# A change to a kernel

A Trainium2 kernel in raw Bass. Each change is traced through the code before it is run; then its result is given, and at the end why.

## The inputs

From the reference program:

~~~python
kernel_name = 'mk_early_fusion_d2_tok_img1024_r4_685913'
~~~

The reference program's inputs, by name, type and shape:

~~~text
x: float32 [16, 3, 96, 96]
txt: float32 [16, 128, 256]
L0_tok_cls_token: float32 [1, 1, 256]
L0_tok_cls_pos_embedding: float32 [1, 1, 256]
L0_tok_ln1_g: float32 [768]
L0_tok_ln1_b: float32 [768]
L0_tok_W: float32 [768, 256]
L0_tok_bias: float32 [256]
L0_tok_ln2_g: float32 [256]
L0_tok_ln2_b: float32 [256]
L0_attn_W_in: float32 [256, 560]
L0_attn_b_in: float32 [560]
L0_attn_A_log: float32 [16]
L0_attn_W_out: float32 [256, 256]
L0_attn_b_out: float32 [256]
L0_ffn_macro_w: float32 [256, 4]
L0_ffn_micro_w: float32 [4, 256, 2]
L0_ffn_gate_w: float32 [8, 256, 512]
L0_ffn_up_w: float32 [8, 256, 512]
L0_ffn_down_w: float32 [8, 512, 256]
L1_attn_Wq: float32 [256, 256]
L1_attn_bq: float32 [256]
L1_attn_Wk: float32 [256, 256]
L1_attn_bk: float32 [256]
L1_attn_Wv: float32 [256, 256]
L1_attn_bv: float32 [256]
L1_attn_Wf: float32 [256, 256]
L1_attn_bf: float32 [256]
L1_ffn_w1: float32 [4, 256, 1024]
L1_ffn_b1: float32 [4, 1024]
L1_ffn_w2: float32 [4, 1024, 256]
L1_ffn_b2: float32 [4, 256]
L1_ffn_wr: float32 [256, 4]
L1_ffn_br: float32 [4]
~~~

## The kernel

This version passes the check below. Parts that the changes do not touch are left out, as marked.

~~~python
from contextlib import ExitStack
import numpy as np
import concourse.bass as bass
from concourse import mybir
F32 = mybir.dt.float32
BF16 = mybir.dt.bfloat16
F16 = mybir.dt.float16
I32 = mybir.dt.int32
U32 = mybir.dt.uint32
ALU = mybir.AluOpType
ACT = mybir.ActivationFunctionType
AX = mybir.AxisListType.X
AXS = [mybir.AxisListType.X, mybir.AxisListType.XY]
P = 128
BATCH, TEXT, D = 16, 128, 256
GRID, PATCH, CH = 6, 16, 3
IMG = GRID * GRID + 1
SEQ = IMG + TEXT
PDIM = PATCH * PATCH * CH
PC = PDIM // P
KC = D // P
PER = 3
IT = -(-BATCH // PER)
IROWS = PER * IMG
IPAD = 112
LAST = BATCH - PER * (IT - 1)
NT = BATCH + IT
# ... lines 28 to 32 left out
G0, E0, F0 = 4, 2, 512
SLOT0 = (BATCH * SEQ + G0 * (P - 1)) // P
W0N = 2 * KC * F0 + (F0 // P) * D
E1, F1, TOPK = 4, 1024, 2
SLOT1 = (TOPK * BATCH * SEQ + E1 * (P - 1)) // P
# ... lines 38 to 47 stand in the diff
SCALE = float(D) ** -0.5
NATT = 4 * KC * D + 3 * SEQ + P + SEQ
NSM1 = 4 * KC + (F1 // P) * E1 + E1 + D
# ... lines 51 to 54 left out
class Region:
    def __init__(self, t, words, at=0):
        self.t, self.words, self.at = t, words, at
    def take(self, shape, dt=F32):
        n = int(np.prod(shape))
        words = n if dt not in (BF16, F16) else ceil_even(n) // 2
        assert self.at + words <= self.words, (self.at, words, self.words)
        ap = self.t[:, self.at:self.at + words]
        self.at += ceil_even(words)
        if dt != F32:
            ap = ap.bitcast(dt)
        if len(shape) == 1:
            return ap
        names = "abcdef"[:len(shape)]
        kw = {c: s for c, s in zip(names[1:], shape[1:])}
        return ap.rearrange(f"p ({' '.join(names)}) -> p {' '.join(names)}", **kw)
class Chain:
    def __init__(self, eng, sem):
        self.eng, self.sem, self.n, self.loop = eng, sem, 0, None
    def link(self, ins):
        ins.then_inc(self.sem, 1)
        if self.loop is None:
            self.n += 1
            self.eng.wait_ge(self.sem, self.n)
        else:
            self.loop[1] += 1
            self.eng.wait_ge(self.sem, self.loop[0] * self.loop[2] + (self.n + self.loop[1]))
# ... lines 82 to 110 left out
def batch_cols(view, t, rows):
# ... lines 112 to 114 left out
    part = view[:, :, bass.ds((t - BATCH) * (PER * SEQ), PER * SEQ)]
# ... lines 116 to 120 left out
def build(nc, txt, patches, wtok, cols, rows_a, consts, pe_table, wsmall, w0, wattn, rows_f, w1, wsmall1,
          b1rows, out, stop=99):
    with ExitStack() as ctx:
        def sb(name, shape, dt=F32):
            return ctx.enter_context(nc.sbuf_tensor(name, shape, dt))
        def sem(name):
            return ctx.enter_context(nc.semaphore(name))
        h = sb("h", [P, NT, D])
        XW, YW = G0 * E0 * W0N, 16900
        X = sb("X", [P, XW])
        Y = sb("Y", [P, YW])
        stage = sb("stage", [P, 2, CW])
        cst = sb("cst", [P, NCST])
# ... lines 134 to 138 left out
        stats = sb("stats", [P, NT, 2, 6])
# ... lines 140 to 144 left out
        rb = sb("rb", [P, 12, NT])
        rc = sb("rc", [P, 12, NT])
        oh = sb("oh", [P, TOPK, 4, NT])
        ohb = sb("ohb", [P, 4, NT], BF16)
        raf = ra.rearrange("p g t -> p (g t)")
        sm = sb("sm", [P, 32])
        hscale = sb("hscale", [P, 4])
        amax = sb("amax", [P, 4])
        gates = sb("gates", [P, TOPK, NT])
        posf = sb("posf", [P, TOPK, NT])
        pos = sb("pos", [P, TOPK, NT], U32)
# ... lines 156 to 172 stand in the diff
        rw = Region(wsm, NWS)
        wbcd = rw.take([KC, 96])
# ... lines 175 to 177 left out
        ry = Region(Y, YW)
# ... lines 179 to 182 left out
        assert rs.at <= ry.at
        wt = ry.take([PC, D])
        sS = Region(Y, YW, rs.at).take([GS])
        rows = ry.take([6, D])
# ... lines 187 to 200 stand in the diff
        xl = rd.take([2, KC, P], F16)
        sg = rd.take([2, F0])
# ... lines 203 to 209 stand in the diff
        tab = X[:, 4 * KC * D:NATT]
        k_cos, k_sin, k_nsin = (tab[:, i * SEQ:(i + 1) * SEQ] for i in range(3))
        k_maskA, k_maskB = tab[:, 3 * SEQ:3 * SEQ + P], tab[:, 3 * SEQ + P:4 * SEQ + P]
# ... lines 213 to 219 stand in the diff
        qT, kT = qkT[:, :, 0], qkT[:, :, 1]
        tcos = rx.take([2, KC, SEQ])
        tsin = rx.take([2, KC, SEQ])
        vb = rx.take([2, 2, D])
        sA1, sB1 = rx.take([P]), rx.take([SEQ])
        pA, pB = rx.take([P]), rx.take([SEQ])
        pT1, pT2 = rx.take([SEQ]), rx.take([SEQ - P])
# ... lines 227 to 233 stand in the diff
        wr1 = rs1.take([KC, 4])
        c_b1c = rs1.take([(F1 // P) * E1])
        c_br = rs1.take([E1])
        c_b2 = rs1.take([D])
        gb1 = rg.take([(F1 // P) * E1])
# ... lines 239 to 254 stand in the diff
        w0l = X[:, XW // 2:XW].bitcast(F16)
        text_loaded = sem("text_loaded")
# ... lines 257 to 259 left out
        zero_ready = sem("zero_ready")
        zeroed = sem("zeroed")
        zeroed1 = sem("zeroed1")
# ... lines 263 to 278 left out
        xn_ready = sem("xn_ready")
# ... lines 280 to 298 left out
        x2_copied = sem("x2_copied")
        stats_ready = sem("stats_ready")
# ... lines 301 to 307 left out
        x_in = [sem("x_in0"), sem("x_in1")]
        x_tr = sem("x_tr")
        x_w = sem("x_w")
# ... lines 311 to 317 left out
        hT_hi = sem("hT_hi")
        hT_lo = sem("hT_lo")
# ... lines 320 to 327 stand in the diff
        amax_row = sem("amax_row")
        amax_all = sem("amax_all")
# ... lines 330 to 362 left out
        biased = sem("biased")
        NSMALL = 6
# ... lines 365 to 371 stand in the diff
                return e * W0N + (up * KC + k) * F0
            def w_out(e, c):
                return e * W0N + 2 * KC * F0 + c * D
            ups, y_banks = 2, (6, 6)
# ... lines 376 to 382 stand in the diff
                return (s * KC + k) * F0
            def w_out(s, c):
                return KC * F1 + (4 * s + c) * D
            ups, y_banks = 1, (6, 2)
        block = ctx.enter_context(nc.Block())
        def dump(sp):
            if stop == 1:
                sp.wait_ge(cls_placed, 48)
                sp.wait_ge(text_loaded, 16)
# ... lines 392 to 412 stand in the diff
                act.wait_ge(xn_tr, before[0] * NT + AHEAD + t + 1)
                nc.scalar.activation(x2T_[:, slot, :, :], PS[:, slot, 0:KC * P].rearrange("p (k r) -> p k r", k=KC),
                                     ACT.Copy).then_inc(x2_copied, 1)
            pipelined(act, NT, copies)
        def pe_route(pe, before, x2T_, pay_, weights, n):
            def product(t, slot):
                pe.wait_ge(x2_copied, before[1] * NT + t + 1)
# ... lines 420 to 423 left out
            for t in range(NT):
                pe.wait_ge(xn_ready, before[0] * NT + t + 1)
# ... lines 426 to 431 left out
        def pe_count(pe, done):
            pe.wait_ge(choice_ready, done + 1)
# ... lines 434 to 437 left out
        def dve_norm(dve, pay_):
            def norm(t, slot, j):
                nc.vector.tensor_scalar(pay_[:, bass.ds(t, 1), 0:D], h[:, bass.ds(t, 1), :], mv[:, bass.ds(t, 1), 0],
                                        rstd[:, bass.ds(t, 1)], ALU.subtract, ALU.mult).then_inc(xn_ready, 1)
            pipelined(dve, NT, norm)
        def moments_of_all(dve, chain, layer):
            dve.wait_ge(stats_ready, layer * NT)
# ... lines 445 to 447 left out
        def over(ap, n):
            return ap.unsqueeze(1).broadcast_to([P, n, NT])
# ... lines 450 to 459 left out
        def positions(dve, chain, choices, tiles, done):
# ... lines 461 to 467 left out
            dve.wait_ge(count_psum, done + 1)
# ... lines 469 to 494 left out
            nc.vector.tensor_copy(slote[:, 0:tiles], sf).then_inc(slots_ready, 1)
# ... lines 496 to 516 left out
            nc.tensor.matmul(PS[:, 3, 256:257], onesf[0:1, :], amax[0:1, 1:2], start=True, stop=True).then_inc(amax_psum, 1)
        def ffn_loads(sp, L):
# ... lines 519 to 526 stand in the diff
        def ffn_pe(pe, L):
            def transpose_x(i, slot, j):
                pe.wait_ge(x_in[slot], 16 * (j + (L.before + 1) // 2 + 1))
# ... lines 530 to 532 left out
            def products_in(i, s, base, slot):
                if s == 0:
                    pe.wait_ge(x_lo, L.before + i + 1)
# ... lines 536 to 544 left out
            def transpose_h(i, s):
                pe.wait_ge(h_ready, 2 * (L.before + i) + s + 1)
# ... lines 547 to 549 left out
            def product_out(i, s, base, slot):
                pe.wait_ge(hT_lo, 2 * (L.before + i) + s + 1)
                if s == 0:
                    wait_from(pe, y_copied, L.before + i + 1 - len(set(L.y_banks)))
# ... lines 554 to 562 left out
            carried = [None, None]
            def tile(i, slot, j):
# ... lines 565 to 568 left out
                if not known(i, 0):
                    last = carried[0] if slot == 1 or isinstance(i, int) and carried[1] == i - 1 else base_of(i - 1)
# ... lines 571 to 586 left out
        def ffn_act(act, L):
            def split_x(i, slot):
                act.wait_ge(x_tr, L.before + i + 1)
                nc.scalar.activation(L.xhi[:, slot].rearrange("p k r -> p (k r)"), PS[:, 7, 0:KC * P], ACT.Copy).then_inc(x_hi, 1)
# ... lines 591 to 598 left out
            def split_h(i, s):
                act.wait_ge(hT_psum, 2 * (L.before + i) + s + 1)
                nc.scalar.activation(L.hi[:, s, :, :].rearrange("p c r -> p (c r)"), PS[:, 4 + s, 0:F0], ACT.Copy,
                                     scale=L.scale)\
                    .then_inc(hT_hi, 1)
            def copy_y(i, slot, j):
# ... lines 605 to 614 stand in the diff
                if L is Layer0:
                    nonlinear(i, 0)
                if not known(i, 0):
# ... lines 618 to 625 stand in the diff
                    nonlinear(i, 1)
                split_h(i, 0)
                if L is not Layer0:
                    nonlinear(i, 1)
                if not known(i, 0):
                    copy_y(i - 1, 1 - slot, j + slot - 1)
# ... lines 632 to 648 stand in the diff
                    dve.wait_ge(x_w, i + 1)
                    dve.wait_ge(up_psum, step)
                    dve.wait_ge(act_out, step)
                    nc.vector.scalar_tensor_tensor(out=L.act_[:, s, :].unsqueeze(1), in0=PS[:, 2 + s, 0:F0].unsqueeze(1),
                                                   scalar=wall[:, bass.ds(i, 1), s], in1=L.mid[:, s, :].unsqueeze(1),
                                                   op0=ALU.mult, op1=ALU.mult).then_inc(h_ready, 1)
                else:
                    dve.wait_ge(gate_psum, step)
                    nc.vector.tensor_tensor(L.mid[:, s, :], PS[:, s, 0:F0], b1b[:, bass.ds(bias + s * F0, F0)],
                                            ALU.add).then_inc(biased, 1)
            def split_h(i, s):
                dve.wait_ge(hT_hi, 2 * (L.before + i) + s + 1)
# ... lines 661 to 677 stand in the diff
            split_h(L.tiles - 1, 1)
# ... lines 679 to 684 stand in the diff
                sp_experts1(sp)
        def act_rest(act, roots):
            roots(4)
            act_dispatch(act, (1, 0), x2T)
            act.wait_ge(logits_ready, 1)
            nc.scalar.activation(rb[:, :, :], ra[:, :, :], ACT.Sigmoid).then_inc(sig_ready, 1)
# ... lines 691 to 696 left out
        def pe_rest(pe):
            pe_route(pe, (1, 0), x2T, pay, wr0, 12)
            pe_count(pe, 0)
            pe.wait_ge(stage_free, AHEAD + XW // CW)
# ... lines 701 to 707 left out
        def tile_rows(t):
            return P if t < BATCH else IROWS if t < NT - 1 else LAST * IMG
        def pool_rest(pool):
            pool.wait_ge(zeroed, 16)
            pool.wait_ge(pay_ready, 1)
            for t in range(NT):
# ... lines 714 to 728 stand in the diff
                pool_experts1(pool)
        def dve_rest(dve, chain, inverse_roots):
            moments_of_all(dve, chain, 1)
            inverse_roots()
            dve_norm(dve, pay)
# ... lines 734 to 748 left out
            for e in range(E0):
                chain.link(nc.vector.tensor_tensor(rc[:, 0:4, :], micro[:, e], oh[:, 0], ALU.mult))
# ... lines 751 to 753 left out
            chain.link(nc.vector.reciprocal(a, a))
# ... lines 755 to 775 stand in the diff
                dve_experts1(dve, chain, inverse_roots)
# ... lines 777 to 786 stand in the diff
                    sp.dma_start(stage[:, k, :], w1[:, bass.ds((2 * n + k) * CW, CW)]).then_inc(stage_full[k], 16)
# ... lines 788 to 795 left out
        def pe_attention(pe):
# ... lines 797 to 804 left out
            def text(b, slot):
                pe.wait_ge(xn_ready, NF + IT + b + 1)
                if known(b, 0):
                    pe.wait_ge(xTi_copied, IT)
# ... lines 809 to 813 left out
            def project(b, slot):
                pe.wait_ge(xTb_copied, b + 1)
                pe.wait_ge(xTb_image, b + 1)
                for bank, w_, done in ((0, wq, q_psum), (1, wk, k_psum)):
# ... lines 818 to 821 left out
                    ins.then_inc(done, 1)
# ... lines 823 to 878 left out
        def act_attention(act, roots):
            roots(5)
            for n in range(IT):
                act.wait_ge(xn_tr, AHEAD + NF + n + 1)
                nc.scalar.activation(xTi[:, :, n * IROWS:(n + 1) * IROWS],
                                     PS[:, 7, 0:KC * P].rearrange("p (k r) -> p k r", k=KC)[:, :, 0:IROWS],
                                     ACT.Copy).then_inc(xTi_copied, 1)
            def text(b, slot):
                act.wait_ge(xn_tr, AHEAD + NF + IT + b + 1)
                nc.scalar.activation(xTb[:, slot, :, IMG:SEQ], PS[:, 7, 0:KC * P].rearrange("p (k r) -> p k r", k=KC),
                                     ACT.Copy).then_inc(xTb_copied, 1)
# ... lines 890 to 931 left out
        def pool_attention(pool):
# ... lines 933 to 940 left out
            def bias(b):
                pool.wait_ge(xn_ready, NF + IT + b + 1)
                nc.gpsimd.tensor_tensor(h[:, b, :], h[:, b, :], rowsF[:, 1, :], ALU.add).then_inc(bf_added, 1)
            def low(n):
                k = n % 2
                pool.wait_ge(w_high, XW // CW + n + 1)
# ... lines 947 to 964 left out
        def dve_attention(dve, chain, inverse_roots):
            moments_of_all(dve, chain, 2)
            inverse_roots()
            dve.wait_ge(y_done, SLOT0)
            def norm(n, t, slot):
                dve.wait_ge(xn_tr, NF + n + 1)
                nc.vector.tensor_scalar(xnF[:, slot:slot + 1, :], h[:, bass.ds(t, 1), :], mv[:, bass.ds(t, 1), 0],
                                        rstd[:, bass.ds(t, 1)], ALU.subtract, ALU.mult).then_inc(xn_ready, 1)
# ... lines 973 to 975 left out
            def rope(b):
                for i, (bank, bias, done) in enumerate(((0, c_bq, q_psum), (1, c_bk, k_psum))):
                    dve.wait_ge(done, b + 1)
# ... lines 979 to 990 left out
            def maxima(b):
# ... lines 992 to 997 left out
                nc.vector.tensor_scalar(nmax, smax, -SCALE, None, ALU.mult).then_inc(s_max, 1)
# ... lines 999 to 1004 left out
            def add_text(b):
                dve.wait_ge(bf_added, IT + b + 1)
                dve.wait_ge(pr_psum, b + 1)
                hb = h[:, bass.ds(b, 1), :]
                nc.vector.tensor_tensor(hb, PS[:, 6, 0:D].unsqueeze(1), hb, ALU.add).then_inc(h3_added, 1)
                dve.wait_ge(h3_added, b + 1)
                nc.vector.bn_stats(stats[:, bass.ds(b, 1), 0, :], hb).then_inc(stats_ready, 1)
# ... lines 1012 to 1038 left out
            for n in range(IT):
# ... lines 1040 to 1044 left out
                nc.vector.bn_stats(stats[:, BATCH + n, 0, :], h[:, BATCH + n, :]).then_inc(stats_ready, 1)
        def sp_experts1(sp):
            sp.wait_ge(h3_added, NT)
            sp.dma_start(b1b, b1rows.broadcast_to([P, E1 * F1])).then_inc(experts1_loaded, 16)
# ... lines 1049 to 1054 stand in the diff
            act.wait_ge(experts1_loaded, 32)
            nc.scalar.activation(gb1, c_b1c, ACT.Gelu).then_inc(gb_ready, 1)
            act.wait_ge(logits_ready, 3)
            nc.scalar.activation(rb[:, 0, :], rb[:, 1, :], ACT.Exp).then_inc(sig_ready, 1)
            for t in range(NT):
                act.wait_ge(gt_psum, t + 1)
                nc.scalar.activation(gT4[0:4, t, :], PS[0:4, t % 2, 0:P], ACT.Copy).then_inc(gt_copied, 1)
            act.wait_ge(scale_ready, 2)
            ffn_act(act, Layer1)
        def pe_experts1(pe):
            pe.wait_ge(experts1_loaded, 32)
            pe_route(pe, (3, 1), x2G, pay1, wr1, 4)
            pe.wait_ge(stage_free, AHEAD + XW // CW + W1W // CW)
# ... lines 1068 to 1081 left out
            for t in range(NT):
                if t >= 2:
                    pe.wait_ge(gt_copied, t - 1)
                nc.tensor.transpose(PS[0:4, t % 2, 0:P], rb[:, 4:8, t], k_ident).then_inc(gt_psum, 1)
# ... lines 1086 to 1092 left out
        def pe_gate_rows(pe, t):
# ... lines 1094 to 1096 left out
            nc.tensor.matmul(PS[:, 2 + t % 2, 0:D], gT4[0:4, t, :], rvec[0:4, :], start=True, stop=True).then_inc(gr_psum, 1)
        def pool_experts1(pool):
            pool.wait_ge(zeroed1, 16)
            pool.wait_ge(pay_ready, 2)
            for t in range(NT):
                r = tile_rows(t)
                for c in range(TOPK):
# ... lines 1104 to 1119 stand in the diff
            dve_norm(dve, pay1)
            dve.wait_ge(experts1_loaded, 32)
# ... lines 1122 to 1124 left out
            for e in range(E1):
# ... lines 1126 to 1133 left out
            nc.vector.tensor_tensor(lg, PS[:, 6, 0:4 * NT].rearrange("p (t g) -> p g t", g=4),
                                    c_br.unsqueeze(2).broadcast_to([P, 4, NT]), ALU.add).then_inc(logits_ready, 1)
# ... lines 1136 to 1140 left out
            nc.vector.tensor_tensor(rb[:, 1, :], v2, v1, ALU.subtract).then_inc(logits_ready, 1)
# ... lines 1142 to 1146 left out
            chain.link(nc.vector.tensor_tensor(rb[:, 4:8, :], oh[:, 0], over(ga, 4), ALU.mult))
            chain.link(nc.vector.tensor_tensor(rb[:, 8:12, :], oh[:, 1], over(gb_, 4), ALU.mult))
            chain.link(nc.vector.tensor_tensor(rb[:, 4:8, :], rb[:, 4:8, :], rb[:, 8:12, :], ALU.add))
            dve.wait_ge(c_psum, 1)
            chain.link(nc.vector.tensor_tensor(cvec[0:4, :], PS[0:4, 5, 0:D], c_b2[0:4, :], ALU.add))
            dve.sem_inc(c_ready, 1)
# ... lines 1153 to 1158 stand in the diff
            for t in range(NT):
                r = tile_rows(t)
# ... lines 1161 to 1163 left out
            def add_bias(a_):
                chain.link(nc.vector.tensor_reduce(amax[:, 3:4], c_b1c, AX, ALU.max, apply_absolute_value=True))
                chain.link(nc.vector.scalar_tensor_tensor(out=a_, in0=a_, scalar=float(D), in1=amax[:, 3:4],
# ... lines 1167 to 1181 stand in the diff
            sp.dma_start(wt, wtok).then_inc(small_loaded, 16)
            sp.dma_start(ccols[:, 0:20], cols).then_inc(small_loaded, 16)
            sp.dma_start(rows.rearrange("p a n -> p (a n)"), rows_a.broadcast_to([P, 6 * D])).then_inc(small_loaded, 16)
            sp.dma_start(cst[:, :], consts).then_inc(small_loaded, 16)
# ... lines 1186 to 1188 left out
            with sp.Fori(0, XW // CW // 2) as n:
                for k in range(2):
                    sp.wait_ge(stage_free, 2 * n + (k + 1))
                    sp.dma_start(stage[:, k, :], w0[:, bass.ds((2 * n + k) * CW, CW)]).then_inc(stage_full[k], 16)
            if stop <= 2:
# ... lines 1194 to 1200 stand in the diff
            for n in range(first, first + words // CW):
                cols_ = slice((n - first) * CW, (n - first + 1) * CW)
                pool.wait_ge(w_high, n + 1)
                nc.gpsimd.tensor_tensor(lo[:, cols_], stage[:, n % 2, :], hi[:, cols_], ALU.subtract)\
# ... lines 1205 to 1211 stand in the diff
            pool.wait_ge(pads_zeroed, 1)
# ... lines 1213 to 1215 left out
            split_chunks(pool, w0h, w0l, XW, 0)
# ... lines 1217 to 1219 left out
        def _(act):
# ... lines 1221 to 1225 left out
            def high_half(high, n, k, j):
                act.wait_ge(stage_full[k], 16 * (j + 1))
                nc.scalar.activation(high[:, bass.ds(n * CW, CW)], stage[:, k, :], ACT.Copy).then_inc(w_high, 1)
# ... lines 1229 to 1237 stand in the diff
                    act.wait_ge(patch_tr, 2 * j + half + 1)
                    if j >= 2:
                        act.wait_ge(tok_psum, j - 1)
                    bank = PS[:, 1 + 2 * (j % 2) + half, 0:3 * IPAD].rearrange("p (c r) -> p c r", c=3)
                    nc.scalar.activation(pT[:, j % 2, 3 * half:3 * half + 3, :], bank, ACT.Copy)\
# ... lines 1243 to 1247 left out
            for b in range(PER):
                n = IT if b < LAST else IT - 1
                act.dma_start(h[b * IMG:b * IMG + 1, BATCH:BATCH + n, :],
                              r_cls[0:1, :].unsqueeze(1).broadcast_to([1, n, D])).then_inc(cls_placed, 16)
            act.sem_inc(xT_copied, AHEAD)
            roots(3)
            def copy_xT(t, rows, slot):
# ... lines 1255 to 1258 left out
                nc.scalar.activation(batch_cols(xT, t, rows), src, ACT.Copy).then_inc(xT_copied, 1)
            act.wait_ge(pads_zeroed, 2)
            token_tiles(act, copy_xT)
            for n in range(9):
                g, c = n // 3, (n % 3) * 2 * SEQ
                act.wait_ge(bcd_psum, n + 1)
                nc.scalar.activation(sD[32 * g:32 * g + 32, c:c + 2 * SEQ], PS[64:96, n % 2 + 2, 0:2 * SEQ],
                                     ACT.Identity, bias=c_bcd[64:96, :]).then_inc(dl_copied, 1)
# ... lines 1267 to 1269 left out
            nc.scalar.activation(sA[0:96, :], sA[0:96, :], ACT.Ln, bias=1.0).then_inc(sp_ready, 1)
            act.wait_ge(delta_ready, 1)
            nc.scalar.activation(sA[0:96, :], sD[0:96, :], ACT.Exp, scale=c_nega).then_inc(decay_ready, 1)
            def gelu_z(t, rows, slot):
                for m in range(KC):
                    act.wait_ge(z_psum, t + 1)
                    ins = nc.scalar.activation(gT[:, slot, m, 0:rows], PS[:, 2 + slot, m * P:m * P + rows], ACT.Gelu,
                                               bias=c_bz[:, m:m + 1])
# ... lines 1278 to 1287 left out
        def _(pe):
# ... lines 1289 to 1334 left out
            def scan_sum():
                pe.wait_ge(sc_ready, 2)
                for t in range(NT):
# ... lines 1338 to 1340 left out
                    rows_ = P if t < BATCH else nb * IMG
                    c = SB * IMG + b * TEXT if t < BATCH else b * IMG
                    part = sA[32 * g:32 * g + 32, c:c + rows_]
# ... lines 1344 to 1374 left out
        def _(dve):
# ... lines 1376 to 1399 left out
            for j in range(IT):
                nc.vector.tensor_scalar(pt[0:IPAD, j, :], pt[0:IPAD, j, :], mv[0:IPAD, j, 0:1], rstd[0:IPAD, j:j + 1],
                                        ALU.subtract, ALU.mult).then_inc(patch_normed, 1)
# ... lines 1403 to 1415 left out
            dve.wait_ge(tok_added, IT)
# ... lines 1417 to 1433 left out
            dve.wait_ge(cls_placed, 16 * PER)
# ... lines 1435 to 1441 left out
            def norm(t, rows, slot):
                dve.wait_ge(xn_tr, t + 1)
                nc.vector.tensor_scalar(xn[:, slot, :], h[:, bass.ds(t, 1), :], mv[:, bass.ds(t, 1), 0],
                                        rstd[:, bass.ds(t, 1)], ALU.subtract, ALU.mult).then_inc(xn_ready, 1)
# ... lines 1446 to 1460 left out
            for lo, hi, at_ in ((0, IMG, 0), (IMG, SEQ, SB * IMG)):
                state, cc = (v[0:96, :].rearrange("p (b s) -> p b s", s=SEQ)[:, :, lo:hi] for v in (sS, sC))
                nc.vector.tensor_tensor(sA[0:96, at_:at_ + SB * (hi - lo)].rearrange("p (b s) -> p b s", b=SB),
                                        state, cc, ALU.mult).then_inc(sc_ready, 1)
            dve.wait_ge(y_psum, 1)
            chain.link(nc.vector.memset(yv[:, :], 0.0))
            for t in range(NT):
                g = (t if t < BATCH else (t - BATCH) * PER) // SB
                rows_ = P if t < BATCH else IROWS if t < NT - 1 else LAST * IMG
# ... lines 1470 to 1472 left out
            def add_scan(t, rows, slot):
# ... lines 1474 to 1479 left out
                nc.vector.tensor_tensor(ht, ht, r_bout[0:rows, :].unsqueeze(1), ALU.add).then_inc(hb_added, 1)
                dve.wait_ge(hb_added, t + 1)
                nc.vector.bn_stats(stats[:, bass.ds(t, 1), 0, :], h[:, bass.ds(t, 1), :]).then_inc(stats_ready, 1)
# ... lines 1483 to 1497 left out
def shape_constants():
    c = np.zeros((P, NCST), np.float32)
    c[:, 0:P] = np.eye(P)
    c[:, P:2 * P] = np.triu(np.ones((P, P)), 1)
    at = 2 * P
    valid = np.ones((P, NT))
    valid[IROWS:, BATCH:] = 0
    valid[LAST * IMG:, NT - 1] = 0
    c[:, at:at + NT] = valid; at += NT
# ... lines 1507 to 1513 stand in the diff
def rope_tables():
    freqs = (np.float32(1.0) / np.float32(10000.0) ** (np.arange(0, D, 2, dtype=np.float32) / np.float32(D)))
    ang = freqs.astype(np.float32)[:, None] * np.arange(SEQ, dtype=np.float32)[None, :]
    cos, sin = np.cos(ang).astype(np.float32), np.sin(ang).astype(np.float32)
    query, key = np.arange(P)[:, None], np.arange(SEQ)[None, :]
# ... lines 1519 to 1521 left out
def lay_out(i):
# ... lines 1523 to 1553 left out
    at = 4 * KC
# ... lines 1555 to 1582 left out
~~~

## The check

Each version is built for the chip and then run in the instruction-level simulator with its race detector on. The run must end, and the outputs must be finite and agree with the reference within bounds. A version can fail by a data race, a semaphore race, a deadlock, NaN or inf, wrong values, a read of memory that it has not written, or a refusal by the build. The simulator fills memory that was never written with NaN and refuses most reads of bytes that still belong to an earlier tile.

## Change 1, to the kernel above

~~~diff
--- before.py
+++ after.py
@@ -38,10 +38,14 @@
 HF = F1 // F0
 W1N = KC * F1 + (F1 // P) * D
 W1W = E1 * W1N
-PAY = D + 2
+PAY0 = D + E0 + 1
+PAY1 = D + 2 * E1
+TOKENS = NT * P
+DUMP = 2 * TOKENS
+RUNS = [(0, 6, P), (6, 6, P), (12, 4, P), (BATCH, IT - 1, IROWS), (NT - 1, 1, LAST * IMG)]
 CW = 1024
 NFULL = -(-BATCH * SEQ // P)
-NCST = 2 * P + NT + 4 * NT + 4 * NFULL + SLOT1
+NCST = 2 * P + NT + 4 * NT + 4 * NFULL + SLOT1 + NT
 NCOL = 22
 NWS = KC * (96 + D + D + 12)
 STOP = 5
@@ -156,17 +160,19 @@
         slotf = sb("slotf", [P, SLOT1])
         slote = sb("slote", [P, SLOT1], I32)
         PS = ctx.enter_context(nc.psum_tensor("PS", [P, 8, 512], F32))
-        xs0 = nc.dram_tensor("xs0", [SLOT0 * P, PAY], F32).ap()
-        ys0 = nc.dram_tensor("ys0", [SLOT0 * P, D], F32).ap()
-        xs1 = nc.dram_tensor("xs1", [SLOT1 * P, D], F32).ap()
-        ys1 = nc.dram_tensor("ys1", [SLOT1 * P, D], F32).ap()
+        xs0 = nc.dram_tensor("xs0", [SLOT0 * P, PAY0], F32).ap()
+        ys0 = nc.dram_tensor("ys0", [DUMP + 1, D], F32).ap()
+        xs1 = nc.dram_tensor("xs1", [SLOT1 * P, PAY1], F32).ap()
+        ys1 = nc.dram_tensor("ys1", [DUMP + 1, D], F32).ap()
+        dest = sb("dest", [P, SLOT1], U32)
         k_ident = cst[:, 0:P]
         k_upper = cst[:, P:2 * P]
         at = 2 * P
         k_valid = cst[:, at:at + NT]; at += NT
         k_reset = cst[:, at:at + 4 * NT]; at += 4 * NT
         k_fill = cst[:, at:at + 4 * NFULL].rearrange("p (g k) -> p g k", g=4); at += 4 * NFULL
-        k_slot = cst[:, at:at + SLOT1]
+        k_slot = cst[:, at:at + SLOT1]; at += SLOT1
+        k_place = cst[:, at:at + NT]
         c_g1, c_b1 = ccols[:, 0:6], ccols[:, 6:12]
         c_bz, c_bq, c_bk = ccols[:, 12:14], ccols[:, 14:16], ccols[:, 16:18]
         c_bcd, c_alog, c_nega = ccols[0:96, 18:19], ccols[0:96, 19:20], ccols[0:96, 20:21]
@@ -187,14 +193,14 @@
         r_g2, r_b2, r_tb, r_cls, r_cpos, r_bout = (rows[:, i, :] for i in range(6))
         pay_at = ry.at
         xT = ry.take([KC, PB * SEQ])
-        pay = Region(Y, YW, pay_at).take([NT, PAY])
+        pay = Region(Y, YW, pay_at).take([NT, PAY0])
         pT = ry.take([2, PC, IPAD])
         xn = ry.take([2, D])
         gT = ry.take([2, KC, P])
-        zt = ry.take([PAY])
+        zt = ry.take([PAY1])
         petab = gT.rearrange("p a k n -> p (a k n)")[:, 0:D]
         rd = Region(Y, YW)
-        xin = rd.take([2, PAY])
+        xin = rd.take([2, PAY0])
         ybuf = rd.take([2, D])
         wall = rd.take([SLOT0, 2])
         xh = rd.take([2, KC, P], F16)
@@ -203,7 +209,7 @@
         hh = rd.take([2, F0])
         hTh = rd.take([2, 4, P], F16)
         hTl = rd.take([2, 4, P], F16)
-        gath = rd.take([4, D])
+        back = rd.take([NT, D])
         x2T = rd.take([2, KC, P])
         rx = Region(X, XW)
         wq, wk, wv, wf = (rx.take([KC, D]) for _ in range(4))
@@ -213,7 +219,6 @@
         rx.at = ceil_even(NATT)
         rowsF = rx.take([2, D])
         xnF = rx.take([2, D])
-        keep = rx.at
         xTi = rx.take([KC, PB * IMG])
         xTb = rx.take([2, KC, SEQ])
         qkT = rx.take([2, 2, KC, SEQ])
@@ -227,7 +232,7 @@
         oTb = rx.take([KC, P])
         oTi = rx.take([KC, PB * IMG])
         nmax, smax, psum_, rsum = (rx.take([2]) for _ in range(4))
-        rg = Region(X, XW, keep)
+        rg = Region(X, XW)
         b1b = rg.take([E1 * F1])
         small1 = rg.take([NSM1])
         rs1 = Region(X, XW, rg.at - ceil_even(NSM1))
@@ -239,16 +244,18 @@
         gbh = rg.take([F1 // P, E1, 4], F16)
         gbl = rg.take([F1 // P, E1, 4], F16)
         cvec, rvec = rg.take([D]), rg.take([D])
-        gT4 = rg.take([NT, P])
-        pay1 = rg.take([NT, D])
+        gT4 = Region(X, XW, rg.at).take([NT, P])
+        back1 = rg.take([NT, D])
+        pay1 = rg.take([NT, PAY1])
+        back0 = pay1.rearrange("p t n -> p (t n)")[:, 0:NT * D].rearrange("p (t n) -> p t n", t=NT)
+        wall1 = rg.take([SLOT1])
         x2G = rg.take([2, KC, P])
-        x1in = rg.take([2, D])
+        x1in = rg.take([2, PAY1])
         y1buf = rg.take([2, D])
         x1h, x1l = rg.take([2, KC, P], F16), rg.take([2, KC, P], F16)
         mid1 = rg.take([2, F0])
         hh1 = rg.take([2, F0])
         h1Th, h1Tl = rg.take([2, 4, P], F16), rg.take([2, 4, P], F16)
-        gathG = rg.take([4, D])
         w1h = Y[:, 0:W1W // 2].bitcast(F16)
         w1l = Y[:, W1W // 2:W1W].bitcast(F16)
         w0h = X[:, 0:XW // 2].bitcast(F16)
@@ -320,8 +327,8 @@
         y_done = sem("y_done")
         y_copied = sem("y_copied")
         y_out = [sem("y_out0"), sem("y_out1")]
-        gathered = [sem(f"gathered{i}") for i in range(4)]
-        gath_used = sem("gath_used")
+        taken_back = [sem(f"taken_back{i}") for i in range(len(RUNS))]
+        added_back = sem("added_back")
         out_written = sem("out_written")
         slots_ready = sem("slots_ready")
         amax_ready = sem("amax_ready")
@@ -365,7 +372,7 @@
         class Layer0:
             scale, unscale = hscale[:, 0:1], hscale[:, 1:2]
             tiles, before, experts = SLOT0, 0, G0
-            rows_in, rows_out, width = xs0, ys0, PAY
+            rows_in, rows_out = xs0, ys0
             wh, wl, per_expert = w0h, w0l, E0 * W0N
             x, y, xhi, xlo, mid, act_, hi, lo = xin, ybuf, xh, xl, sg, hh, hTh, hTl
             def w_in(e, k, up):
@@ -376,7 +383,7 @@
         class Layer1:
             scale, unscale = hscale[:, 2:3], hscale[:, 3:4]
             tiles, before, experts = SLOT1, SLOT0, E1
-            rows_in, rows_out, width = xs1, ys1, D
+            rows_in, rows_out = xs1, ys1
             wh, wl, per_expert = w1h, w1l, W1N
             x, y, xhi, xlo, mid, act_, hi, lo = x1in, y1buf, x1h, x1l, mid1, hh1, h1Th, h1Tl
             def w_in(s, k, up):
@@ -392,21 +399,25 @@
             if stop == 2:
                 sp.wait_ge(hb_added, NT)
             if stop == 3:
-                sp.wait_ge(gath_used, NT)
+                sp.wait_ge(added_back, len(RUNS))
             if stop == 4:
                 sp.wait_ge(h3_added, NT)
                 sp.wait_ge(stage_free, AHEAD + XW // CW + W1W // CW)
-            if stop > 4:
-                sp.wait_ge(gath_used, NT + TOPK * NT)
             n = store_out(sp)
             sp.wait_ge(out_written, 16 * n)
         def store_out(sp, n=0):
-            sp.dma_start(out[:, IMG:SEQ, :].rearrange("b s d -> s b d"), h[:, 0:BATCH, :]).then_inc(out_written, 16)
-            n += 1
-            for b in range(BATCH):
-                r = (b % PER) * IMG
-                sp.dma_start(out[b, 0:IMG, :], h[r:r + IMG, BATCH + b // PER, :]).then_inc(out_written, 16)
-                n += 1
+            for k, (t, tiles, r) in enumerate(RUNS):
+                if stop > 4:
+                    sp.wait_ge(added_back, len(RUNS) + 2 * (k + 1))
+                if r == P:
+                    sp.dma_start(out[t:t + tiles, IMG:SEQ, :].rearrange("b s d -> s b d"), h[:, t:t + tiles, :])\
+                        .then_inc(out_written, 16)
+                    n += 1
+                    continue
+                for b in range(PER * (t - BATCH), min(BATCH, PER * (t - BATCH + tiles))):
+                    first = (b % PER) * IMG
+                    sp.dma_start(out[b, 0:IMG, :], h[first:first + IMG, BATCH + b // PER, :]).then_inc(out_written, 16)
+                    n += 1
             return n
         def act_dispatch(act, before, x2T_):
             def copies(t, slot, j):
@@ -519,8 +530,7 @@
             def load(i, slot, j):
                 if not (isinstance(i, int) and i < 2):
                     sp.wait_ge(x_tr, L.before + i - 1)
-                    if L is Layer0:
-                        sp.wait_ge(x_w, i - 1)
+                    sp.wait_ge(x_w, L.before + i - 1)
                 sp.dma_start(L.x[:, slot, :], L.rows_in[bass.ds(i * P, P), :])\
                     .then_inc(x_in[slot], 16)
             pipelined(sp, L.tiles, load)
@@ -605,10 +615,8 @@
                 act.wait_ge(y_done, L.before + i + 1)
                 if not (isinstance(j, int) and j == 0):
                     act.wait_ge(y_out[slot], 16 * ((L.before + 1) // 2 + j))
-                nc.scalar.activation(L.y[:, slot, :], PS[:, L.y_banks[slot], 0:D], ACT.Copy, scale=L.unscale).then_inc(y_copied, 1)
-            def store_y(i, slot):
-                act.wait_ge(y_copied, L.before + i + 1)
-                act.dma_start(L.rows_out[bass.ds(i * P, P), :], L.y[:, slot, :]).then_inc(y_out[slot], 16)
+                nc.scalar.activation(L.y[:, slot, :], PS[:, L.y_banks[slot], 0:D], ACT.Copy,
+                                     scale=L.unscale if L is Layer0 else wall1[:, bass.ds(i, 1)]).then_inc(y_copied, 1)
             def tile(i, slot, j):
                 if known(i, 0):
                     split_x(0, 0)
@@ -618,8 +626,6 @@
                     split_h(i - 1, 1)
                 if L is not Layer0:
                     nonlinear(i, 0)
-                if not (isinstance(i, int) and i < 2):
-                    store_y(i - 2, slot)
                 if not known(i, L.tiles - 1):
                     split_x(i + 1, 1 - slot)
                 if L is Layer0:
@@ -632,17 +638,29 @@
             pipelined(act, L.tiles, tile)
             n = L.tiles - 1
             split_h(n, 1)
-            store_y(n - 1, (n - 1) % 2)
             copy_y(n, n % 2, n // 2)
-            store_y(n, n % 2)
+        def ffn_pool(pool, L):
+            for i in range(L.tiles):
+                pool.wait_ge(x_w, L.before + i + 1)
+                pool.wait_ge(y_copied, L.before + i + 1)
+                nc.gpsimd.indirect_dma_start(out=L.rows_out, out_offset=bass.IndirectOffsetOnAxis(ap=dest[:, i:i + 1], axis=0),
+                                             in_=L.y[:, i % 2, :], in_offset=None).then_inc(y_out[i % 2], 16)
+        def take_back(sp, L, choice, buffer, tile0, n, r, done):
+            rows_ = L.rows_out[choice * TOKENS + tile0 * P:choice * TOKENS + (tile0 + n) * P, :]
+            sp.dma_start(buffer[0:r, tile0:tile0 + n, :], rows_.rearrange("(t p) n -> p t n", p=P)[0:r, :, :])\
+                .then_inc(done, 16)
         def ffn_dve(dve, L):
-            def split_x(i, slot, j):
+            def split_x(i, slot, j, e):
                 dve.wait_ge(x_hi, L.before + i + 1)
                 nc.vector.tensor_tensor(L.xlo[:, slot].rearrange("p k r -> p (k r)"), PS[:, 7, 0:KC * P],
                                         L.xhi[:, slot].rearrange("p k r -> p (k r)"), ALU.subtract).then_inc(x_lo, 1)
+                dve.wait_ge(x_in[slot], 16 * (j + (L.before + 1) // 2 + 1))
                 if L is Layer0:
-                    dve.wait_ge(x_in[slot], 16 * (j + 1))
-                    nc.vector.tensor_copy(wall[:, bass.ds(i, 1), :], L.x[:, slot:slot + 1, D:PAY]).then_inc(x_w, 1)
+                    nc.vector.tensor_copy(wall[:, bass.ds(i, 1), :], L.x[:, slot:slot + 1, D:D + E0])
+                    nc.vector.tensor_copy(dest[:, bass.ds(i, 1)], L.x[:, slot, D + E0:PAY0]).then_inc(x_w, 1)
+                else:
+                    nc.vector.tensor_scalar(wall1[:, bass.ds(i, 1)], L.x[:, slot, bass.ds(e + D, 1)], L.unscale, None, ALU.mult)
+                    nc.vector.tensor_copy(dest[:, bass.ds(i, 1)], L.x[:, slot, bass.ds(e + (D + E1), 1)]).then_inc(x_w, 1)
             def combine(i, s, bias):
                 step = 2 * (L.before + i) + s + 1
                 if L is Layer0:
@@ -661,17 +679,23 @@
                 nc.vector.scalar_tensor_tensor(out=L.lo[:, s, :, :].rearrange("p c r -> p (c r)"), in0=PS[:, 4 + s, 0:F0],
                                                scalar=L.scale, in1=L.hi[:, s, :, :].rearrange("p c r -> p (c r)"),
                                                op0=ALU.mult, op1=ALU.subtract).then_inc(hT_lo, 1)
+            def expert_of(i):
+                if L is Layer0:
+                    return None
+                return dve.value_load(slote[0:1, bass.ds(i, 1)], min_val=0, max_val=E1 - 1)
+            carried = [None, None]
             def tile(i, slot, j):
+                e = carried[0] if slot == 1 or isinstance(i, int) and carried[1] == i else expert_of(i)
                 if known(i, 0):
-                    split_x(0, 0, 0)
-                bias = None
-                if L is not Layer0:
-                    bias = dve.value_load(slote[0:1, bass.ds(i, 1)], min_val=0, max_val=E1 - 1) * F1
+                    split_x(0, 0, 0, e)
+                bias = None if L is Layer0 else e * F1
                 combine(i, 0, bias)
                 if not known(i, 0):
                     split_h(i - 1, 1)
                 if not known(i, L.tiles - 1):
-                    split_x(i + 1, 1 - slot, j + slot)
+                    following = expert_of(i + 1)
+                    split_x(i + 1, 1 - slot, j + slot, following)
+                    carried[:] = [following, i + 1 if isinstance(i, int) else None]
                 combine(i, 1, bias)
                 split_h(i, 0)
             pipelined(dve, L.tiles, tile)
@@ -679,6 +703,10 @@
         def sp_rest(sp):
             sp.wait_ge(scattered, 16 * NT)
             ffn_loads(sp, Layer0)
+            for k in range(2):
+                sp.wait_ge(y_out[k], 16 * ((SLOT0 + 1 - k) // 2))
+            for k, (t, n, r) in enumerate(RUNS):
+                take_back(sp, Layer0, 0, back, t, n, r, taken_back[k])
             if stop > 3:
                 sp_attention(sp)
             if stop > 4:
@@ -714,15 +742,7 @@
                 r = tile_rows(t)
                 nc.gpsimd.indirect_dma_start(out=xs0, out_offset=bass.IndirectOffsetOnAxis(ap=pos[0:r, 0, t:t + 1], axis=0),
                                              in_=pay[0:r, t, :], in_offset=None).then_inc(scattered, 16)
-            for k in range(2):
-                pool.wait_ge(y_out[k], 16 * ((SLOT0 + 1 - k) // 2))
-            for t in range(NT):
-                r = tile_rows(t)
-                if t >= 4:
-                    pool.wait_ge(gath_used, t - 3)
-                nc.gpsimd.indirect_dma_start(out=gath[0:r, t % 4, :], out_offset=None, in_=ys0,
-                                             in_offset=bass.IndirectOffsetOnAxis(ap=pos[0:r, 0, t:t + 1], axis=0))\
-                    .then_inc(gathered[t % 4], 16)
+            ffn_pool(pool, Layer0)
             if stop > 3:
                 pool_attention(pool)
             if stop > 4:
@@ -755,21 +775,20 @@
             chain.link(nc.vector.tensor_tensor(a, a, score, ALU.mult))
             for e in range(E0):
                 chain.link(nc.vector.tensor_tensor(pay[:, :, D + e], u[:, e, :], a, ALU.mult))
+            chain.link(nc.vector.tensor_copy(pay[:, :, D + E0], k_place))
             positions(dve, chain, 1, SLOT0, 0)
             dve.sem_inc(pay_ready, 1)
             dve.wait_ge(stage_free, AHEAD + XW // CW)
             gate_up = w0h.rearrange("p (e n) -> p e n", e=G0 * E0)[:, :, 0:2 * KC * F0]
             dve_scale(dve, chain, gate_up, 0, lambda a_: None)
             ffn_dve(dve, Layer0)
-            for t in range(NT):
-                r = tile_rows(t)
-                dve.wait_ge(gathered[t % 4], 16 * (t // 4 + 1))
-                nc.vector.tensor_tensor(h[0:r, t, :], h[0:r, t, :], gath[0:r, t % 4, :], ALU.add).then_inc(gath_used, 1)
-                if t:
-                    dve.wait_ge(gath_used, t)
-                    nc.vector.bn_stats(stats[:, t - 1, 0, :], h[:, t - 1, :]).then_inc(stats_ready, 1)
-            dve.wait_ge(gath_used, NT)
-            nc.vector.bn_stats(stats[:, NT - 1, 0, :], h[:, NT - 1, :]).then_inc(stats_ready, 1)
+            for k, (t, n, r) in enumerate(RUNS):
+                dve.wait_ge(taken_back[k], 16)
+                nc.vector.tensor_tensor(h[0:r, t:t + n, :], h[0:r, t:t + n, :], back[0:r, t:t + n, :], ALU.add)\
+                    .then_inc(added_back, 1)
+                dve.wait_ge(added_back, k + 1)
+                for i in range(t, t + n):
+                    nc.vector.bn_stats(stats[:, i, 0, :], h[:, i, :]).then_inc(stats_ready, 1)
             if stop > 3:
                 dve_attention(dve, chain, inverse_roots)
             if stop > 4:
@@ -777,10 +796,10 @@
         NF = 2 * NT
         def sp_attention(sp):
             sp.wait_ge(y_done, SLOT0)
-            sp.wait_ge(gath_used, NT)
             sp.dma_start(X[:, 0:NATT], wattn).then_inc(attn_loaded, 16)
             sp.dma_start(rowsF.rearrange("p a n -> p (a n)"), rows_f.broadcast_to([P, 2 * D])).then_inc(attn_loaded, 16)
             first = XW // CW
+            sp.wait_ge(added_back, len(RUNS))
             with sp.Fori(0, W1W // CW // 2) as n:
                 for k in range(2):
                     sp.wait_ge(stage_free, first + 2 * n + (k + 1))
@@ -1049,6 +1068,11 @@
             sp.dma_start(small1, wsmall1).then_inc(experts1_loaded, 16)
             sp.wait_ge(scattered, 16 * 3 * NT)
             ffn_loads(sp, Layer1)
+            for k in range(2):
+                sp.wait_ge(y_out[k], 16 * ((SLOT0 + 1 - k) // 2 + (SLOT1 + 1 - k) // 2))
+            for k, (t, n, r) in enumerate(RUNS):
+                take_back(sp, Layer1, 0, back0, t, n, r, taken_back[k])
+                take_back(sp, Layer1, 1, back1, t, n, r, taken_back[k])
         def act_experts1(act, roots):
             roots(6)
             act_dispatch(act, (3, 1), x2G)
@@ -1104,16 +1128,7 @@
                     nc.gpsimd.indirect_dma_start(
                         out=xs1, out_offset=bass.IndirectOffsetOnAxis(ap=pos[0:r, c, t:t + 1], axis=0),
                         in_=pay1[0:r, t, :], in_offset=None).then_inc(scattered, 16)
-            for k in range(2):
-                pool.wait_ge(y_out[k], 16 * ((SLOT0 + 1 - k) // 2 + (SLOT1 + 1 - k) // 2))
-            for n in range(TOPK * NT):
-                t, c = n // TOPK, n % TOPK
-                r = tile_rows(t)
-                if n >= 4:
-                    pool.wait_ge(gath_used, NT + n - 3)
-                nc.gpsimd.indirect_dma_start(
-                    out=gathG[0:r, n % 4, :], out_offset=None, in_=ys1,
-                    in_offset=bass.IndirectOffsetOnAxis(ap=pos[0:r, c, t:t + 1], axis=0)).then_inc(gathered[n % 4], 16)
+            ffn_pool(pool, Layer1)
         def dve_experts1(dve, chain, inverse_roots):
             moments_of_all(dve, chain, 3)
             inverse_roots()
@@ -1153,6 +1168,11 @@
             chain.link(nc.vector.tensor_tensor(rvec[0:4, :], c_b2[0:4, :], cvec[0:4, :], ALU.subtract))
             dve.wait_ge(c_psum, 2)
             chain.link(nc.vector.tensor_tensor(rvec[0:4, :], PS[0:4, 4, 0:D], rvec[0:4, :], ALU.add))
+            chain.link(nc.vector.tensor_copy(pay1[:, :, D:D + E1], rb[:, 4:8, :].rearrange("p g t -> p t g")))
+            places = rb[:, 8:12, :]
+            chain.link(nc.vector.scalar_tensor_tensor(out=places, in0=oh[:, 1], scalar=float(TOKENS), in1=over(k_place, 4),
+                                                      op0=ALU.mult, op1=ALU.add))
+            chain.link(nc.vector.tensor_copy(pay1[:, :, D + E1:PAY1], places.rearrange("p g t -> p t g")))
             positions(dve, chain, TOPK, SLOT1, 1)
             dve.sem_inc(pay_ready, 1)
             dve.sem_inc(r_ready, 1)
@@ -1167,15 +1187,12 @@
                                                           op0=ALU.mult, op1=ALU.add))
             dve_scale(dve, chain, w1h.rearrange("p (e n) -> p e n", e=E1)[:, :, 0:KC * F1], 1, add_bias)
             ffn_dve(dve, Layer1)
-            used = [(NT + 3 - k) // 4 for k in range(4)]
-            for n in range(TOPK * NT):
-                t, c = n // TOPK, n % TOPK
-                r = tile_rows(t)
-                dve.wait_ge(gathered[n % 4], 16 * (used[n % 4] + n // 4 + 1))
-                if c:
-                    dve.wait_ge(gath_used, NT + n)
-                nc.vector.scalar_tensor_tensor(out=h[0:r, t, :], in0=gathG[0:r, n % 4, :], scalar=gates[0:r, c, t:t + 1],
-                                               in1=h[0:r, t, :], op0=ALU.mult, op1=ALU.add).then_inc(gath_used, 1)
+            for k, (t, n, r) in enumerate(RUNS):
+                dve.wait_ge(taken_back[k], 16 * 3)
+                for c, part in enumerate((back0, back1)):
+                    nc.vector.tensor_tensor(h[0:r, t:t + n, :], h[0:r, t:t + n, :], part[0:r, t:t + n, :], ALU.add)\
+                        .then_inc(added_back, 1)
+                    dve.wait_ge(added_back, len(RUNS) + 2 * k + c + 1)
         @block.sync
         def _(sp):
             sp.dma_start(pt[0:IPAD, :, :], patches.rearrange("j r f -> r j f")).then_inc(patches_loaded, 16)
@@ -1194,7 +1211,7 @@
                 dump(sp)
                 return
             sp.dma_start(xs1.rearrange("(a p) n -> p a n", p=P),
-                         zt[:, 0:D].unsqueeze(1).broadcast_to([P, SLOT1, D])).then_inc(zeroed1, 16)
+                         zt.unsqueeze(1).broadcast_to([P, SLOT1, PAY1])).then_inc(zeroed1, 16)
             sp_rest(sp)
             dump(sp)
         def split_chunks(pool, hi, lo, words, first):
@@ -1205,7 +1222,8 @@
                     .then_inc(stage_free, 1)
         @block.gpsimd
         def _(pool):
-            nc.gpsimd.memset(zt, 0.0).then_inc(zero_ready, 1)
+            nc.gpsimd.memset(zt[:, 0:PAY1 - E1], 0.0).then_inc(zero_ready, 1)
+            nc.gpsimd.memset(zt[:, PAY1 - E1:PAY1], float(DUMP)).then_inc(zero_ready, 1)
             nc.gpsimd.memset(onesb[:, :], 1.0).then_inc(consts_ready, 1)
             nc.gpsimd.memset(onesf[:, :], 1.0).then_inc(consts_ready, 1)
             nc.gpsimd.memset(xT[:, :, BATCH * SEQ:], 0.0).then_inc(pads_zeroed, 1)
@@ -1229,9 +1247,9 @@
             act.wait_ge(small_loaded, 16 * NSMALL)
             chain.link(nc.scalar.activation(c_nega, c_alog, ACT.Exp))
             nc.scalar.mul(c_nega, c_nega, -1.0).then_inc(nega_ready, 1)
-            act.wait_ge(zero_ready, 1)
+            act.wait_ge(zero_ready, 2)
             act.dma_start(xs0.rearrange("(a p) n -> p a n", p=P),
-                          zt.unsqueeze(1).broadcast_to([P, SLOT0, PAY])).then_inc(zeroed, 16)
+                          zt[:, PAY1 - E1 + 1 - PAY0:PAY1 - E1 + 1].unsqueeze(1).broadcast_to([P, SLOT0, PAY0])).then_inc(zeroed, 16)
             roots(1)
             for j in range(IT):
                 for half in range(2):
@@ -1507,7 +1525,8 @@
     reset = np.ones((4, NT)); reset[:, 0] = 0
     c[:, at:at + 4 * NT] = reset.reshape(-1); at += 4 * NT
     c[:, at:at + 4 * NFULL] = np.tile(np.arange(NFULL) * P, 4); at += 4 * NFULL
-    c[:, at:at + SLOT1] = np.arange(SLOT1)
+    c[:, at:at + SLOT1] = np.arange(SLOT1); at += SLOT1
+    c[:, at:at + NT] = np.arange(P)[:, None] + P * np.arange(NT)
     return c
 def chunks(w, parts):
     return w.reshape(parts, P, -1).transpose(1, 0, 2)
~~~

### Trace

1. Hunks in order.
- Constants: `PAY` splits into `PAY0` = 259 and `PAY1` = 264. `TOKENS`, `DUMP` and `RUNS` appear, and `NCST` grows by NT.
- DRAM: `ys0` and `ys1` become [DUMP+1, D]. `dest` and `k_place` are new.
- Y regions: `pay`, `zt` and `xin` widen. `gath` [4, D] becomes `back` [NT, D], taken before `x2T`.
- X regions: `rg` restarts at 0. `gT4` shares bytes with `back1`, `back0` with `pay1`, and `wall1` is new.
- Semaphores: `taken_back` and `added_back` replace `gathered` and `gath_used`.
- `store_out` runs per RUN. FFN: `x_w` is used in both layers, the ACT store becomes a Pool scatter through `dest`, and Layer1 scales by `wall1`.
- `take_back`, the DVE additions, payload columns, `zt` memsets and DMA slices, and `k_place` data.

2. Sizes. SEQ = 37 + 128 = 165, IT = 6, NT = 22, SLOT0 = 3148 // 128 = 24, SLOT1 = 5788 // 128 = 45. TOKENS = 2816 and DUMP = 5632. `ys0` row 5632 is the dump row, inside DUMP+1 rows. RUNS cover tiles 0-5, 6-11, 12-15, 16-20 and 21, which is all 22.

3. `zt` slices. The memsets put zeros in columns 0..259 and 5632.0 in 260..263. The xs0 source is columns 2..260, 259 wide, whose last is DUMP. The xs1 source is all 264, with four DUMP columns at D+E1. Both layouts match `dest`. ACT waits `zero_ready` at 2, which needs both memsets. The slices close.

4. X space. `b1b` 4096, `small1` 300, small tensors and `cvec`/`rvec` bring the start of `back1` near 5100. Then 5632 + 5808 + 46 + 512 + 528 + 512 + 512 + 1024 + 1024 + 1024 = 16622 gives about 21700, under XW = 8 × 3072 = 24576.
Does `rg` at 0 overwrite live attention tables? `sp.wait_ge(h3_added, NT)` precedes `dma_start(b1b...)`, and the last h3 additions follow the attention products.

5. X aliases. `back0` is loaded after `y_out` completes for Layer1, which follows `scattered` at 16·3·NT, so `pay1` has been read. `back1` over `gT4`: the gate rows feed earlier PE work, and the FFN follows. Neither collides on the printed lines.

6. Y space, new `rd`, from 0: `xin` 518, `ybuf` 512 (1030), `wall` 48 (1078), `xh` 256 (1334), `xl` 256 (1590), `sg` 1024 (2614), `hh` 1024 (3638), `hTh` 512 (4150), `hTl` 512 (4662), `back` 5632 (10294), `x2T` 512 (10806). Before, with `xin` 516 and `gath` 1024, `x2T` lay at 5684..6196.
Where is `pay`? It starts at `pay_at`, with left-out takes before it. Two bounds exist.

7. Upper bound: after `pay_at`, `ry` takes `xT` [KC, PB*SEQ], `pT` 1344, `xn` 512, `gT` 512 and `zt`. PB is at least 16 because `xT[:, :, BATCH*SEQ:]` is addressed, so `xT` is at least 5280. With YW = 16900 and the assert in `take`, `pay_at` is at most about 9000 (about 8330 for PB = 18).
Lower bound: `wt` and `rows` alone put `pay_at` at 3072 or more. The old `pay` was 22 × 258 = 5676 words. In the passing kernel, `x2T` at 5684..6196 is written during the dispatch that reads `pay`. A `pay_at` from 3072 to 6195 would put `x2T` inside `pay`, wholly or in part, and spoil a tile before its scatter. The passing version therefore has `pay_at` at 6196 or more.

8. New overlap: `pay` covers [`pay_at`, `pay_at` + 5698), so it starts no later than about 9000 and ends no earlier than 11894. `x2T` at 10294..10806 lies wholly inside it. For `pay_at` = 8000, tile 8 covers 10072..10331, tile 9 reaches 10590 and tile 10 reaches 10849, so `x2T` falls on tiles 8 to 10.

9. Does anything order those accesses? DVE: `nc.vector.tensor_scalar(pay_[:, bass.ds(t, 1), 0:D], ...).then_inc(xn_ready, 1)`, with no wait inside `norm`; it runs through t = 0..21. PE waits `xn_ready` for t + 1 and transposes. ACT waits `xn_tr` for t + 1, then writes `x2T_[:, slot, :, :]`.
First trip: ACT's copy of tile 0 needs only norm(0). DVE's norm(9) waits for nothing from ACT. With `pay_at` = 8000 both write the same SBUF words, and no semaphore joins them.
Middle trip: PE's transpose of tile 9 reads `pay` tile 9 while ACT may be writing `x2T` for tile 8; `xn_tr` orders only ACT behind PE.
Last trip: ACT's copies of tiles 20 and 21 leave activations where the payload of the covered tiles should be for the scatter. The race exists on any schedule because no edge is present; wrong payload would follow it.

10. Remaining places. `back` also overlaps `pay`, but `take_back` follows `scattered` 16·NT and `y_out`, so that alias closes. `dest` and `wall` come from one DVE FIFO with `x_w` on the later copy; Pool waits `x_w` i + 1 and `y_copied` i + 1. `y_out[slot]` is waited on before ACT reuses `L.y`. Loads wait `x_w` L.before + i − 1 before refilling the slot. `taken_back` reaches 16, then 48 in full, at both waits. `wall1` is written before `combine` of that tile, and ACT reads it after `y_done`. PSUM is not an operand of the new Pool DMA, as the Trainium skill's PSUM page requires.

11. Weighing. The FFN rewrite and its counts hold on the printed lines. The enlarged `back` pushes `x2T` into `pay` for every permitted `pay_at`. The first meeting is in the Layer 0 dispatch, between ACT's copies and DVE's unwaited norms, well before any output. The forecast is a data race in SBUF, with wrong values as the consequence if the race were overlooked.

Verdict before the run: it fails with a data race (chance of passing: 8 in 100).

### Result

The version failed with a data race.

~~~text
RaceCondition: Single-core race (core 0)
WRITE(Y) without proper synchronization with prior op READ(Y) which is PE instruction #307, but this WRITE is only synchronized with PE instructions through #294.
Prior Instruction I-2090 :  PE Matmult wait:S[x2_copied]>=3 out=[dt.float32@PS_set+3096:[[4096, 128], [1, 12]]] in=[dt.float32@wsm_set+1216:[[1240, 128], [1, 12]], dt.float32@Y_set+10294:[[16900, 128], [1, 128]]] start_tensor_calc=True stop_tensor_calc=False tile_size=(128, 128) tile_position=(0, 0) 
Current Instruction I-6189 : DVE TensorScalarPtr out=[dt.float32@Y_set:R[DVE_tmp_6187][[16900, 128], [1, 256]]] in=[dt.float32@h_set:R[DVE_tmp_6194][[5632, 128], [1, 256]], dt.float32@mv_set:R[DVE_tmp_6200][[44, 128], [2, 1]], dt.float32@rs4_set:R[DVE_tmp_6206][[88, 128], [1, 1]]] op0=AluOpType.subtract reverse0=False op1=AluOpType.mult reverse1=False apply_transpose=False is_tensor_scalar_addr=False is_scalar_tensor_tensor=False is_tensor_tensor_scan=False negate_second_output=False  update:S[xn_ready]++1
~~~

## Trying a fix

Step 8 found this overlap and step 9 the missing order. `Y_set+10294` is the start of `x2T` from step 6; the PE Matmult I-2090 may still be reading it when the DVE norm I-6189 writes `pay` with `xn_ready`. The repair must place `x2T` below `pay`, before `back`.

~~~diff
--- before.py
+++ after.py
@@ -210,6 +210,6 @@
         hTh = rd.take([2, 4, P], F16)
         hTl = rd.take([2, 4, P], F16)
+        x2T = rd.take([2, KC, P])
         back = rd.take([NT, D])
-        x2T = rd.take([2, KC, P])
         rx = Region(X, XW)
         wq, wk, wv, wf = (rx.take([KC, D]) for _ in range(4))
~~~

`x2T` moves to 4662..5174, below the bound of 6196 for `pay_at`, and `back` to 5174..10806, so the total stays the same. `back` still overlaps `pay`, but its loads follow `scattered` and `y_out`. Early tensors at the new place are likely dead by the dispatch. The main risk is a fault hidden behind the first: scatters that share the row `DUMP`, or the new register offsets in Layer1. Chance of passing: 77 in 100.

The patched version failed with a data race.

~~~text
RaceCondition: Single-core race (core 0)
WRITE(ys0) without proper synchronization with prior op WRITE(ys0) that updates y_out0 to 192, but this WRITE only waited on y_out0 >= 176. Both are SDMA packets (numbered per (queue, engine) ring, over the whole run, in the order their producers registered them): prior is packets on SWDGE queue 0 (qPoolDynamic) engines 8,9,10,11,12,13,14,15 (#44 on engine 0); current is packets on SWDGE queue 0 (qPoolDynamic) engines 0,1,2,3,4,5,6,7,8,9,10,11,12,13,14,15 (#45 on engine 0): the two DMAs spray these bytes over their engines differently (or the simulator does not know which engine moves which by [cut]
[cut]
~~~

### A second try, on top of the first

The first fault is gone and one that it hid now shows: two Pool scatters write common bytes of `ys0`; the message is cut at the end. `y_out0` reaches 192 with its twelfth scatter, that of tile 22. The scatter of tile 23 waits for `y_copied` at 24, and the only `y_out0` count behind that is 176, which `copy_y` waited for before tile 22. `zt` gives unused slots the index `DUMP`, so partly filled and empty tiles likely share that row. Engines 8 to 15 against 0 to 15 fit this, and no order holds across engines. The change's scatter in `ffn_pool` set it off. Each scatter must wait for the one before. Layer1 runs the same lines, so one wait mends both; separate dump rows would need new payload data.

~~~diff
--- before.py
+++ after.py
@@ -644,4 +644,6 @@
                 pool.wait_ge(x_w, L.before + i + 1)
                 pool.wait_ge(y_copied, L.before + i + 1)
+                if i:
+                    pool.wait_ge(y_out[(i - 1) % 2], 16 * ((L.before + 1) // 2 + (i - 1) // 2 + 1))
                 nc.gpsimd.indirect_dma_start(out=L.rows_out, out_offset=bass.IndirectOffsetOnAxis(ap=dest[:, i:i + 1], axis=0),
                                              in_=L.y[:, i % 2, :], in_offset=None).then_inc(y_out[i % 2], 16)
~~~

Tile 23 now waits for `y_out0` at 16 * 12 = 192, and Layer1 counts on from 12 scatters per slot. The next increment of the awaited semaphore comes from a later Pool scatter, so the wait adds no semaphore race. Pool waits only for its own earlier DMA, so no cycle arises. Nothing reads row `DUMP`, since `take_back` ends before it. Layer1's offsets and aliases remain the risk, behind a plain closure here. Chance of passing: 77 in 100.

The patched version passed the check.

The run confirms both patches together in the simulator; the patched version was not run on a chip. The first hunk alone failed, and the second was not run alone. Moving `x2T` cures the first fault; the wait orders the shared writes, giving up overlap between successive scatters. "Each scatter must wait for the one before" claims too much: only scatters sharing `DUMP` need that order. "The repair must place `x2T` below `pay`" also claims too much: any bytes that no other live view holds during the dispatch would serve. The words marked likely rest on left-out lines.

## Why change 1 failed

A view may be written over the bytes of another only after the last use of the other's value, and something, such as a semaphore, must order the write behind that use. Before the change, `x2T` lay below `pay`. A chip would be harmed there: engines run unsynchronised (the Trainium skill's overview), and ACT's copies could replace payload rows before the scatter.

The writes of two DMAs to one row need an order, such as the second being issued behind a wait for the first one's completion, made by its own engine or passed on through another; sharing a queue is not enough. Previously each store wrote its own rows of `ys0`. On a chip the row `DUMP` may hold either writer's data, which nothing reads. The missing order there changes no output, so the wait serves the check. Slots of one scatter that share `DUMP` stay unordered among themselves.

The trace in hindsight. Steps 6 to 9 decided the first fault: the sum to 10294, the bounds on `pay_at`, and the missing wait in `norm`. The trace stressed ACT's copy against DVE's norm; the message reports the same overlap through PE's read of `x2T`.

The lower bound in step 7 infers from the earlier kernel's passing, and step 8's `pay_at` of 8000 is an example. Step 4 leans on left-out attention lines.

Step 10 did not ask whether successive Pool scatters, whose unused slots all target `DUMP`, are ordered. Step 11's claim that the FFN rewrite holds was therefore too strong, as the second race showed. The patched version's pass supports the remaining counts in the simulator.

To carry over. When a buffer grows inside one of several Regions laid over the same tensor, recompute the address of every buffer taken after it and compare it with views live in the other Regions at the same phase; the assert in `take` checks only the end of its own Region. When separate scatters share a dump row, this check asks that they be ordered even if nothing reads the row; on a chip the order affects results only where the row is read.
